# A change to a kernel

A Trainium2 kernel in raw Bass. Each change is traced through the code before it is run; then its result is given, and at the end why.

## The inputs

From the reference program:

~~~python
kernel_name = 'mk_gnn_ffn_d2_gnn_r8_ddf2d8'
~~~

The reference program's inputs, by name, type and shape:

~~~text
x: float32 [1250, 512]
src: int32 [21250]
dst: int32 [21250]
L0_gnn_Wl0: float32 [512, 512]
L0_gnn_bl0: float32 [512]
L0_gnn_Wr0: float32 [512, 512]
L0_gnn_Wl1: float32 [512, 512]
L0_gnn_bl1: float32 [512]
L0_gnn_Wr1: float32 [512, 512]
L0_ffn_w_q: float32 [512, 512]
L0_ffn_keys: float32 [8, 256, 2, 32]
L0_ffn_weight_down_embed: float32 [8192, 512]
L0_ffn_weight_up_embed: float32 [8192, 512]
L1_gnn_W1: float32 [512, 512]
L1_gnn_b1: float32 [512]
L1_gnn_W2: float32 [512, 512]
L1_gnn_b2: float32 [512]
L1_ffn_r_w1: float32 [512, 128]
L1_ffn_r_b1: float32 [128]
L1_ffn_r_w2: float32 [128, 3]
L1_ffn_r_b2: float32 [3]
L1_ffn_wq0: float32 [512, 512]
L1_ffn_wk0: float32 [512, 512]
L1_ffn_wv0: float32 [512, 512]
L1_ffn_wo0: float32 [512, 512]
L1_ffn_wq1: float32 [512, 512]
L1_ffn_wk1: float32 [512, 256]
L1_ffn_wv1: float32 [512, 256]
L1_ffn_wo1: float32 [512, 512]
L1_ffn_wq2: float32 [512, 512]
L1_ffn_wk2: float32 [512, 64]
L1_ffn_wv2: float32 [512, 64]
L1_ffn_wo2: float32 [512, 512]
~~~

## The kernel

This version passes the check below. Parts that the changes do not touch are left out, as marked.

~~~python
from contextlib import ExitStack
import concourse.bass as bass
from concourse import mybir
FP32 = mybir.dt.float32
BF16 = mybir.dt.bfloat16
FP16 = mybir.dt.float16
I32 = mybir.dt.int32
U32 = mybir.dt.uint32
ALU = mybir.AluOpType
ACT = mybir.ActivationFunctionType
X = mybir.AxisListType.X
NODES, D = 1250, 512
ROWS = 125
TILES = NODES // ROWS
FC = D // 128
EDGES = 21250
EROWS = 125
PER = 5
GROUPS = EDGES // (EROWS * PER)
WIN = 46
SLOTS = TILES + 1
WINDOWS = -(-NODES // WIN)
ADJ_W = NODES + WIN
OH_W = NODES + 3
HEADS, DKEY, KEYS, TOPK = 8, 32, 256, 16
GRID = TOPK * TOPK
DHEAD = 64
LN_EPS = 1e-5
BN_SCALE = float(1.0 / (1.0 + 1e-5) ** 0.5)
REPLACED = -3.0e38
TAKEN = -1.0e38
FREE = 1
GELU_A, GELU_C = 0.044715, 0.7978845608028654
KV_OPTS = (8, 4, 1)
SC = [(0, 512), (512, 1024), (1024, NODES)]
TB = [(0, 4), (4, 8), (8, TILES)]
def build(nc, a, out):
    ctx = ExitStack()
    with ctx:
        def sb(name, shape, dt=FP32):
            return ctx.enter_context(nc.sbuf_tensor(name, shape, dt))
        def sem(name):
            return ctx.enter_context(nc.semaphore(name))
        ds = bass.ds
# ... lines 45 to 47 left out
        xs = sb("xs", [128, TILES, D])
        wA = sb("wA", [128, FC, D])
        wB = sb("wB", [128, FC, D])
        wC = sb("wC", [128, FC, D])
        wD = sb("wD", [128, FC, D])
        wdT = sb("wdT", [128, FC, GRID])
        wu = sb("wu", [128, 2, D])
        sim = sb("sim", [128, HEADS, KEYS])
        grid = sb("grid", [128, HEADS, GRID])
        left = sb("left", [128, HEADS, GRID])
        row = sb("row", [128, D])
        colA = sb("colA", [128, FC, ROWS])
        colB = sb("colB", [128, FC, ROWS])
# ... lines 61 to 93 left out
        nmax = sb("nmax", [128, HEADS])
        psum_p = sb("psum_p", [128, HEADS])
        rinv = sb("rinv", [128, HEADS])
        ps = ctx.enter_context(nc.psum_tensor("ps", [128, 8, 512], FP32))
        xsf = xs[:, :, :].rearrange("p t n -> p (t n)")
        EG = EROWS * PER
# ... lines 100 to 119 left out
        def words(t):
            return t[:, :, :].rearrange("p a b -> p (a b)")
# ... lines 122 to 126 left out
        adjf = adj[:, :, :].rearrange("p a b -> p (a b)")
        vals = adjf[:, 0:TILES * D].rearrange("p (t n) -> p t n", n=D)
        probs = [adjf[0:ROWS, 5120 + 1250 * i:6370 + 1250 * i] for i in range(2)]
        probT = [adjf[0:ROWS, 7620 + 1250 * i:8870 + 1250 * i].rearrange("p (t n) -> p t n", n=ROWS) for i in range(2)]
        attn = adjf[0:ROWS, 10120:10632]
        outs = adjf[0:ROWS, 10632:11144]
        regAf = regA[:, :, :].rearrange("p t n -> p (t n)")
        keyT = regAf[:, 0:FC * NODES].rearrange("p (c n) -> p c n", n=NODES)
        x4T = regBf[:, 0:FC * NODES].rearrange("p (c n) -> p c n", n=NODES)
        rw1 = wdT[:, :, 0:128]
        def cols(bank):
            return ps[:, bank, 0:FC * ROWS].rearrange("p (c n) -> p c n", n=ROWS)
        psAgg, psTr, psQ = cols(0), cols(1), cols(3)
        psOut = ps[0:ROWS, 2, :]
# ... lines 141 to 146 left out
        def psS(i, c):
            return ps[0:ROWS, 3 * i + c, 0:SC[c][1] - SC[c][0]]
        def psSall(i):
            return ps[0:ROWS, 3 * i:3 * i + 3, :].rearrange("p a b -> p (a b)")[:, 0:NODES]
        psPT = ps[0:ROWS, 6, :]
        psPV = ps[0:ROWS, 7, :]
# ... lines 153 to 224 left out
        n_aggT = sem("n_aggT")
# ... lines 226 to 228 left out
        x3_done = sem("x3_done")
# ... lines 230 to 232 left out
        x4_tr = sem("x4_tr")
        x4_trT = sem("x4_trT")
# ... lines 235 to 242 left out
        kv_arrived = sem("kv_arrived")
        kv_ready = sem("kv_ready")
        qo_arrived = sem("qo_arrived")
        qo_ready = sem("qo_ready")
        k_cols = sem("k_cols")
        k_k = sem("k_k")
        k_kS = sem("k_kS")
        k_v = sem("k_v")
        k_vS = sem("k_vS")
        a_cols = sem("a_cols")
        a_q = sem("a_q")
        a_qT = sem("a_qT")
        a_s = sem("a_s")
        a_max = sem("a_max")
        a_exp = sem("a_exp")
        a_pt = sem("a_pt")
        a_ptS = sem("a_ptS")
        a_ptS2 = sem("a_ptS2")
        a_pv = sem("a_pv")
        a_dve = sem("a_dve")
        a_norm = sem("a_norm")
        a_otr = sem("a_otr")
        a_oT = sem("a_oT")
        a_o = sem("a_o")
        a_out = sem("a_out")
        stored = sem("stored")
        out_free = sem("out_free")
        FREED = (
# ... lines 271 to 273 left out
            n_aggT, x3_done, x4_tr, x4_trT, k_kS, k_v, k_vS, a_pt, a_ptS, a_ptS2,
            a_exp, a_o, a_out, out_free)
        block = ctx.enter_context(nc.Block())
        def w_view(ap):
            return ap.rearrange("(f p) n -> p f n", p=128)
        @block.sync
        def _(sp):
            sp.dma_start(src_i, a["src"].rearrange("(g e) -> g e", e=EG)).then_inc(edges_in, 16)
            sp.dma_start(dst_i, a["dst"].rearrange("(g e) -> g e", e=EG)).then_inc(edges_in, 16)
            sp.dma_start(regA[0:ROWS, :, :], a["x"].rearrange("(t p) n -> p t n", p=ROWS)).then_inc(x_in, 16)
            for freed in FREED:
                sp.sem_inc(freed, FREE)
            sp.dma_start(wA[:, :, :], w_view(a["Wl0T"])).then_inc(sage0_in, 16)
            sp.dma_start(wB[:, :, :], w_view(a["Wr0T"])).then_inc(sage0_in, 16)
            for i, n in enumerate(("bl0", "bl1", "b2")):
                sp.dma_start(biases[32 * i:32 * i + 1, :], a[n].rearrange("(o n) -> o n", o=1)).then_inc(bias_in, 16)
            sp.dma_start(wC[:, :, :], w_view(a["Wl1T"])).then_inc(sage1_in, 16)
            sp.dma_start(wD[:, :, :], w_view(a["Wr1T"])).then_inc(sage1_in, 16)
            sp.dma_start(wdT[:, :, :], w_view(a["wdT"][:, 0:GRID])).then_inc(expert_in, 16)
            sp.dma_start(wu[:, :, :], a["wu"][0:GRID, :].rearrange("(e p) n -> p e n", p=128)).then_inc(expert_in, 16)
            sp.dma_start(b1c[:, :], a["b1c"]).then_inc(b1_in, 16)
            sp.dma_start(rb1[:, :], a["rb1"].rearrange("(p o) -> p o", o=1)).then_inc(b1_in, 16)
            sp.dma_start(rw2[:, :], a["rw2"]).then_inc(b1_in, 16)
            sp.dma_start(rb2[:, :], a["rb2"].rearrange("(o n) -> o n", o=1)).then_inc(b1_in, 16)
            sp.wait_ge(s0_dense, TILES + FREE)
            sp.dma_start(wA[:, :, :], w_view(a["wq"])).then_inc(peer_in, 16)
            sp.wait_ge(keys_zero, 1)
            for h in range(HEADS):
                b = h % 4
                sp.dma_start(keyb[32 * b:32 * b + 32, h // 4, KEYS * b:KEYS * b + KEYS],
                             a["keysT"][0, h]).then_inc(peer_in, 16)
            with sp.Fori(0, TILES) as t:
                sp.wait_ge(x1_norm, t + FREE)
                sp.dma_start(xres[0:ROWS, :], a["x"].rearrange("(t p) n -> p t n", p=ROWS)[:, ds(t, 1), :]
                             ).then_inc(x_again, 16)
            sp.wait_ge(s1_dense, TILES + FREE)
            sp.dma_start(wC[:, :, :], w_view(a["W1"])).then_inc(gin_in, 16)
            sp.dma_start(wD[:, :, :], w_view(a["W2"])).then_inc(gin_in, 16)
            sp.wait_ge(f_hid, TILES + FREE)
            sp.dma_start(rw1, w_view(a["rw1"])).then_inc(router_in, 16)
            sp.wait_ge(r_sel, 1)
            sel = sp.value_load(seli[0:1, 0:1], min_val=0, max_val=2)
            for i, n_kv in enumerate(KV_OPTS):
                reps = HEADS // n_kv
                with sp.If(sel == i):
                    for w, n in ((wA, "wk"), (wB, "wv")):
                        for f in range(FC):
                            for r in range(reps):
                                dst = w[:, f, :].rearrange("p (k r d) -> p k r d", r=reps, d=DHEAD)[:, :, r, :]
                                sp.dma_start(dst, w_view(a[f"{n}{i}"])[:, f, :].rearrange("p (k d) -> p k d", d=DHEAD)
                                             ).then_inc(kv_arrived, 16)
                    sp.wait_ge(n_dense, TILES)
                    sp.dma_start(wC[:, :, :], w_view(a[f"wq{i}"])).then_inc(qo_arrived, 16)
                    sp.dma_start(wD[:, :, :], w_view(a[f"wo{i}"])).then_inc(qo_arrived, 16)
                    sp.wait_ge(kv_arrived, 16 * 2 * reps * FC)
            sp.sem_inc(kv_ready, 1)
            sp.wait_ge(qo_arrived, 32)
            sp.sem_inc(qo_ready, 1)
            with sp.Fori(0, TILES) as t:
                sp.wait_ge(a_out, t + 1 + FREE)
                sp.dma_start(out.rearrange("(t p) n -> p t n", p=ROWS)[:, ds(t, 1), :], outs).then_inc(stored, 16)
                sp.wait_ge(stored, 16 * t + 16)
                sp.sem_inc(out_free, 1)
            sp.wait_ge(stored, 16 * TILES)
        @block.gpsimd
        def _(g):
            nc.gpsimd.memset(ident[:, :], 0.0).then_inc(consts_set, 1)
            nc.gpsimd.memset(nhalf[:, :], -0.5).then_inc(consts_set, 1)
            nc.gpsimd.memset(ones_b[:, :], 1.0).then_inc(consts_set, 1)
            nc.gpsimd.memset(ones_r[:, :], 1.0).then_inc(consts_set, 1)
            g.wait_ge(consts_set, 4)
            nc.gpsimd.affine_select(out=ident[:, :], in_=ident[:, :], compare_op=ALU.not_equal, fill=1.0, base=0,
# ... lines 346 to 348 left out
            nc.gpsimd.iota(iota_w, pattern=[[1, WIN]], base=0, channel_multiplier=0,
                           allow_small_or_imprecise_dtypes=True).then_inc(iotas_set, 1)
            nc.gpsimd.memset(adjf, 0.0).then_inc(adj_zero, 1)
            def inv_std(n, dve_sem, dve_at, sem_out, b):
                g.wait_ge(dve_sem, dve_at)
                g.nop(nofuse=True)
                nc.gpsimd.tensor_scalar(rstd[0:ROWS, b:b + 1], mv[0:ROWS, b, 1:2], LN_EPS, None, ALU.add
                                        ).then_inc(sem_out, 1)
                g.wait_ge(sem_out, n + 1)
                nc.gpsimd.tensor_tensor(rstd[0:ROWS, b:b + 1], rstd[0:ROWS, b:b + 1], nhalf[0:ROWS, 0:1], ALU.pow
                                        ).then_inc(sem_out, 1)
# ... lines 360 to 413 left out
            def coefficients(t):
                g.wait_ge(b_pS, t + 1 + FREE)
                g.wait_ge(g_done, t + 1 + FREE)
                nc.gpsimd.tensor_tensor(coef[:, :], coef[:, :], gelu[:, :], ALU.mult).then_inc(b_coef, 1)
            def residual2(t):
                g.wait_ge(b_upS, t + 1 + FREE)
                nc.gpsimd.tensor_tensor(xs[0:ROWS, ds(t, 1), :], xs[0:ROWS, ds(t, 1), :], ups[0:ROWS, :].unsqueeze(1),
                                        ALU.add).then_inc(x2_done, 1)
# ... lines 422 to 452 left out
            with g.Fori(0, TILES) as t:
                g.wait_ge(x4_trT, TILES + FREE)
                g.wait_ge(k_v, t + FREE)
                g.nop(nofuse=True)
                nc.gpsimd.tensor_copy(colB[:, :, :], x4T[:, :, ds(t * ROWS, ROWS)]).then_inc(k_cols, 1)
            g.wait_ge(k_v, TILES + FREE)
            with g.Fori(0, TILES) as t:
                g.wait_ge(a_o, t + FREE)
                g.nop(nofuse=True)
                nc.gpsimd.tensor_copy(colB[:, :, :], x4T[:, :, ds(t * ROWS, ROWS)]).then_inc(a_cols, 1)
        @block.scalar
        def _(act):
            with act.Fori(0, TILES) as t:
                act.wait_ge(s0_tr, t + 1 + FREE)
                act.wait_ge(s0_dense, t + FREE)
                nc.scalar.copy(colB[:, :, :], psTr).then_inc(s0_trT, 1)
                act.wait_ge(s0_dense, t + 1 + FREE)
                nc.scalar.activation(regB[0:ROWS, ds(t, 1), :], psOut.unsqueeze(1), ACT.Relu).then_inc(s0_out, 1)
            def rows_T(t):
                act.wait_ge(s1_tr, t + 1)
                act.wait_ge(f_q, t + FREE)
                nc.scalar.copy(colB[:, :, :], psTr).then_inc(s1_trT, 1)
            def front(t):
                act.wait_ge(f_tr, t + 1 + FREE)
# ... lines 477 to 528 left out
            def x4_T(t):
                act.wait_ge(x4_tr, t + 1 + FREE)
                nc.scalar.copy(x4T[:, :, ds(t * ROWS, ROWS)], psTr).then_inc(x4_trT, 1)
# ... lines 532 to 544 left out
            act.wait_ge(r_hid, 1)
            nc.scalar.activation(hidr[:, :], psE[:, 0:1], ACT.Relu, bias=rb1[:, 0:1]).then_inc(r_hidS, 1)
            act.wait_ge(r_dve, 2)
            nc.scalar.activation(rt[0:1, 8:11], rt[0:1, 0:3], ACT.Exp, bias=rt[0:1, 4:5],
                                 accum_out=rt[0:1, 12:13]).then_inc(r_exp, 1)
            with act.Fori(0, TILES) as t:
                act.wait_ge(k_k, t + 1)
                nc.scalar.copy(keyT[:, :, ds(t * ROWS, ROWS)], psQ).then_inc(k_kS, 1)
            with act.Fori(0, TILES) as t:
                act.wait_ge(a_q, t + 1)
                nc.scalar.mul(colA[:, :, :], cols(6), DHEAD ** -0.5).then_inc(a_qT, 1)
                for h in range(HEADS):
                    if h >= 1:
                        act.wait_ge(a_pt, 3 * HEADS * t + 3 * h + FREE)
                        nc.scalar.copy(probT[(h - 1) % 2][:, 8:10, :],
                                       psPT[:, 0:2 * ROWS].rearrange("p (t n) -> p t n", n=ROWS)).then_inc(a_ptS2, 1)
                    act.wait_ge(a_max, HEADS * t + h + 1)
                    nc.scalar.activation(probs[h % 2], psSall(h % 2), ACT.Exp, bias=nmax[0:ROWS, h:h + 1],
                                         accum_out=psum_p[0:ROWS, h:h + 1]).then_inc(a_exp, 1)
                act.wait_ge(a_pt, 3 * HEADS * (t + 1) + FREE)
                nc.scalar.copy(probT[(HEADS - 1) % 2][:, 8:10, :],
                               psPT[:, 0:2 * ROWS].rearrange("p (t n) -> p t n", n=ROWS)).then_inc(a_ptS2, 1)
                act.wait_ge(a_otr, t + 1)
                nc.scalar.copy(colB[:, :, :], cols(6)).then_inc(a_oT, 1)
        @block.vector
        def _(v):
# ... lines 571 to 575 left out
            v.wait_ge(edge_dve, 3)
            nc.vector.tensor_scalar(rel_f, dst_f, bm[:, 0:1], None, ALU.subtract).then_inc(edge_dve, 1)
            v.wait_ge(edge_dve, 4)
            nc.vector.tensor_reduce(bm[:, 1:2], rel_f, X, ALU.max).then_inc(edge_dve, 1)
            v.wait_ge(edge_cols, 1)
            nc.vector.tensor_copy(src_c.rearrange("p g j -> p j g"),
# ... lines 582 to 674 left out
            def mean_T2(t):
                v.wait_ge(f_hid, t + FREE)
                mean_T(t, s1_agg, s1_dense, s1_aggT)
# ... lines 678 to 799 left out
            v.wait_ge(r_dve, 1)
            nc.vector.tensor_reduce(rt[0:1, 4:5], rt[0:1, 0:3], X, ALU.max, negate=True).then_inc(r_dve, 1)
            v.wait_ge(r_exp, 1)
            nc.vector.reciprocal(rt[0:1, 13:14], rt[0:1, 12:13]).then_inc(r_dve, 1)
            v.wait_ge(r_dve, 3)
            nc.vector.tensor_scalar(rt[0:1, 16:19], rt[0:1, 8:11], rt[0:1, 13:14], None, ALU.mult).then_inc(r_dve, 1)
            v.wait_ge(r_dve, 4)
            nc.vector.tensor_reduce(rt[0:1, 20:21], rt[0:1, 16:19], X, ALU.max).then_inc(r_dve, 1)
            v.wait_ge(r_dve, 5)
            nc.vector.tensor_scalar(rt[0:1, 24:27], rt[0:1, 16:19], rt[0:1, 20:21], None, ALU.is_lt).then_inc(r_dve, 1)
            v.wait_ge(r_dve, 6)
            nc.vector.tensor_scalar(rt[0:1, 28:29], rt[0:1, 25:26], 1.0, None, ALU.add).then_inc(r_dve, 1)
            v.wait_ge(r_dve, 7)
            nc.vector.tensor_tensor(seli[0:1, 0:1], rt[0:1, 28:29], rt[0:1, 24:25], ALU.mult).then_inc(r_sel, 1)
            with v.Fori(0, TILES) as t:
                v.wait_ge(k_v, t + 1 + FREE)
                nc.vector.tensor_copy(vals[0:ROWS, ds(t, 1), :], psOut.unsqueeze(1)).then_inc(k_vS, 1)
            def probs_T(t, h, c):
                lo, hi = TB[c]
                v.wait_ge(a_pt, 3 * HEADS * t + 3 * h + c + 1 + FREE)
                nc.vector.tensor_copy(probT[h % 2][:, lo:hi, :],
                                      psPT[:, 0:(hi - lo) * ROWS].rearrange("p (t n) -> p t n", n=ROWS)
                                      ).then_inc(a_ptS, 1)
            with v.Fori(0, TILES) as t:
                for h in range(HEADS):
                    if h >= 1:
                        probs_T(t, h - 1, 0)
                        probs_T(t, h - 1, 1)
                    v.wait_ge(a_s, HEADS * t + h + 1)
                    v.wait_ge(a_exp, HEADS * t + FREE)
                    nc.vector.tensor_reduce(nmax[0:ROWS, h:h + 1], psSall(h % 2), X, ALU.max, negate=True
                                            ).then_inc(a_max, 1)
                probs_T(t, HEADS - 1, 0)
                probs_T(t, HEADS - 1, 1)
                v.wait_ge(a_exp, HEADS * t + HEADS + FREE)
                nc.vector.reciprocal(rinv[0:ROWS, :], psum_p[0:ROWS, :]).then_inc(a_dve, 1)
                v.wait_ge(a_dve, t + 1)
                v.wait_ge(a_pv, HEADS * (t + 1))
                nc.vector.tensor_tensor(attn.rearrange("p (h d) -> p h d", d=DHEAD), psPV.rearrange("p (h d) -> p h d", d=DHEAD),
                                        rinv[0:ROWS, :].unsqueeze(2).broadcast_to([ROWS, HEADS, DHEAD]),
                                        ALU.mult).then_inc(a_norm, 1)
                v.wait_ge(a_o, t + 1 + FREE)
                v.wait_ge(out_free, t + FREE)
                nc.vector.tensor_tensor(outs.unsqueeze(1), ps[0:ROWS, 7, :].unsqueeze(1), xs[0:ROWS, ds(t, 1), :], ALU.add
                                        ).then_inc(a_out, 1)
        @block.tensor
        def _(pe):
# ... lines 847 to 855 left out
            tr(psE[0:1, 2 * PER * GROUPS:(2 * PER + 1) * GROUPS], bm[:, 0:1], idg)
            tr(psE[0:1, (2 * PER + 1) * GROUPS:(2 * PER + 2) * GROUPS], bm[:, 1:2], idg).then_inc(edge_cols, 1)
            def count(b, ohs):
                for t in range(TILES):
# ... lines 860 to 885 left out
            def transpose4(o, x):
                for f in range(FC):
                    last = tr(o[:, f, :], x[:, 128 * f:128 * f + 128], idr)
                return last
            def to_rows(o, lhs, w, start=True, stop=True):
                for f in range(FC):
                    last = mm(o, lhs[:, f, :], w[:, f, :], start=start and f == 0, stop=stop and f == FC - 1)
                return last
            def to_cols(o, w, rhs):
                for c in range(o.shape[1]):
                    for f in range(FC):
                        last = mm(o[:, c, :], w[:, f, 128 * c:128 * c + 128], rhs[:, f, :],
                                  start=f == 0, stop=f == FC - 1)
                return last
            def bias(o, i, stop):
                return mm(o, ones_r[32 * i:32 * i + 1, :], biases[32 * i:32 * i + 1, :], start=False, stop=stop)
# ... lines 902 to 970 left out
            def gin(t):
                pe.wait_ge(n_aggT, t + FREE)
                aggregate(t, regA).then_inc(n_agg, 1)
# ... lines 974 to 1000 left out
            pe.wait_ge(r_hidS, 1)
            mm(psE[0:1, 4:7], hidr[:, :], rw2[:, :], start=True, stop=True).then_inc(r_logit, 1)
            pe.wait_ge(kv_ready, 1)
            with pe.Fori(0, TILES) as t:
                pe.wait_ge(k_cols, t + 1)
                pe.wait_ge(k_kS, t + FREE)
                to_cols(psQ, wA, colB).then_inc(k_k, 1)
                pe.wait_ge(k_vS, t + FREE)
                to_rows(psOut, colB, wB).then_inc(k_v, 1)
            pe.wait_ge(qo_ready, 1)
            pe.wait_ge(k_kS, TILES + FREE)
            pe.wait_ge(k_vS, TILES + FREE)
            def score(t, h, c):
                r = slice(64 * (h % 2), 64 * (h % 2) + 64)
                if c == 0 and h >= 2:
                    pe.wait_ge(a_exp, HEADS * t + h - 1 + FREE)
                last = mm(psS(h % 2, c), colA[r, h // 2, :], keyT[r, h // 2, SC[c][0]:SC[c][1]], start=True, stop=True)
                if c == 2:
                    last.then_inc(a_s, 1)
            def prob_tr(t, h, c):
                lo, hi = TB[c]
                pe.wait_ge(a_exp, HEADS * t + h + 1 + FREE)
                if c == 0:
                    pe.wait_ge(a_ptS2, HEADS * t + h + FREE)
                else:
                    pe.wait_ge(a_ptS, 2 * HEADS * t + 2 * h + c + FREE)
                for k in range(lo, hi):
                    last = tr(psPT[:, ROWS * (k - lo):ROWS * (k - lo + 1)], probs[h % 2][:, ROWS * k:ROWS * (k + 1)], idr)
                last.then_inc(a_pt, 1)
            def prob_v(t, h):
                pe.wait_ge(a_ptS, 2 * HEADS * t + 2 * h + 2 + FREE)
                pe.wait_ge(a_ptS2, HEADS * t + h + 1 + FREE)
                for k in range(TILES):
                    last = mm(psPV[:, DHEAD * h:DHEAD * (h + 1)], probT[h % 2][:, k, :],
                              vals[0:ROWS, k, DHEAD * h:DHEAD * (h + 1)], start=k == 0, stop=k == TILES - 1)
                last.then_inc(a_pv, 1)
            with pe.Fori(0, TILES) as t:
                pe.wait_ge(a_cols, t + 1)
                pe.wait_ge(a_out, t + FREE)
                to_cols(cols(6), wC, colB).then_inc(a_q, 1)
                pe.wait_ge(a_qT, t + 1)
                for c in range(3):
                    score(t, 0, c)
                for h in range(HEADS):
                    for c in range(3):
                        if h + 1 < HEADS:
                            score(t, h + 1, c)
                        prob_tr(t, h, c)
                    if h >= 1:
                        prob_v(t, h - 1)
                prob_v(t, HEADS - 1)
                pe.wait_ge(a_norm, t + 1)
                transpose4(cols(6), attn).then_inc(a_otr, 1)
                pe.wait_ge(a_oT, t + 1)
                to_rows(ps[0:ROWS, 7, :], colB, wD).then_inc(a_o, 1)
def kernel(x, src, dst, L0_gnn_Wl0, L0_gnn_bl0, L0_gnn_Wr0, L0_gnn_Wl1, L0_gnn_bl1, L0_gnn_Wr1, L0_ffn_w_q,
# ... lines 1057 to 1073 left out
    for name, value in given.items():
        v = np.ascontiguousarray(value)
        arrays[f"in_{name}"] = v
        aps[name] = nc.dram_tensor(f"in_{name}", v.shape, mybir.dt.from_np(v.dtype), kind="ExternalInput").ap()
    out = nc.dram_tensor("out_x", (NODES, D), FP32, kind="ExternalOutput").ap()
# ... lines 1079 to 1082 left out
~~~

## The check

Each version is built for the chip and then run in the instruction-level simulator with its race detector on. The run must end, and the outputs must be finite and agree with the reference within bounds. A version can fail by a data race, a semaphore race, a deadlock, NaN or inf, wrong values, a read of memory that it has not written, or a refusal by the build. The simulator fills memory that was never written with NaN and refuses most reads of bytes that still belong to an earlier tile.

## Change 1, to the kernel above

~~~diff
--- before.py
+++ after.py
@@ -32,7 +32,8 @@
 FREE = 1
 GELU_A, GELU_C = 0.044715, 0.7978845608028654
 KV_OPTS = (8, 4, 1)
-SC = [(0, 512), (512, 1024), (1024, NODES)]
+SC = [[(0, 512), (512, 1024), (1024, NODES)], [(286, 798), (798, NODES), (0, 286)]]
+OWN = [(0, 1024), (286, NODES)]
 TB = [(0, 4), (4, 8), (8, TILES)]
 def build(nc, a, out):
     ctx = ExitStack()
@@ -52,9 +53,10 @@
         wD = sb("wD", [128, FC, D])
         wdT = sb("wdT", [128, FC, GRID])
         wu = sb("wu", [128, 2, D])
-        sim = sb("sim", [128, HEADS, KEYS])
-        grid = sb("grid", [128, HEADS, GRID])
-        left = sb("left", [128, HEADS, GRID])
+        work = sb("work", [128, 3, HEADS, KEYS])
+        sim = work[:, 0, :, :]
+        grid = work[:, 1, :, :]
+        left = work[:, 2, :, :]
         row = sb("row", [128, D])
         colA = sb("colA", [128, FC, ROWS])
         colB = sb("colB", [128, FC, ROWS])
@@ -92,7 +94,8 @@
         basei = sb("basei", [1, GROUPS], I32)
         flagi = sb("flagi", [1, 2], I32)
         nmax = sb("nmax", [128, HEADS])
-        psum_p = sb("psum_p", [128, HEADS])
+        psum_p = sb("psum_p", [128, 2, HEADS])
+        psums = sb("psums", [128, HEADS])
         rinv = sb("rinv", [128, HEADS])
         ps = ctx.enter_context(nc.psum_tensor("ps", [128, 8, 512], FP32))
         xsf = xs[:, :, :].rearrange("p t n -> p (t n)")
@@ -118,20 +121,25 @@
             "p (b j w) -> p b j w", b=2, j=PER)
         iota_n = regBf[0:EROWS, 3500:3500 + 640].bitcast(FP16)[:, 0:OH_W]
         def words(t):
-            return t[:, :, :].rearrange("p a b -> p (a b)")
+            return t.rearrange("p a b -> p (a b)")
         oh_src = [[oh_src0[:, j, :] for j in range(PER)],
                   [words((sim, sim, grid, grid, left)[j])[0:EROWS, 640 * (j % 2):640 * (j % 2) + 640].bitcast(BF16)[:, 0:OH_W]
                    for j in range(PER)]]
         rdeg = adj[:, TILES, 0:NODES]
         keyb = wB[:, :, :].rearrange("p a b -> p (a b)").rearrange("p (c n) -> p c n", c=2)
         adjf = adj[:, :, :].rearrange("p a b -> p (a b)")
-        vals = adjf[:, 0:TILES * D].rearrange("p (t n) -> p t n", n=D)
-        probs = [adjf[0:ROWS, 5120 + 1250 * i:6370 + 1250 * i] for i in range(2)]
-        probT = [adjf[0:ROWS, 7620 + 1250 * i:8870 + 1250 * i].rearrange("p (t n) -> p t n", n=ROWS) for i in range(2)]
-        attn = adjf[0:ROWS, 10120:10632]
-        outs = adjf[0:ROWS, 10632:11144]
+        key_h = adjf[:, 0:5000].bitcast(FP16).rearrange("p (h n) -> p h n", n=NODES)
+        key_l = adjf[:, 5000:10000].bitcast(FP16).rearrange("p (h n) -> p h n", n=NODES)
+        probs = [adjf[0:ROWS, 10000 + 1250 * i:11250 + 1250 * i] for i in range(2)]
+        cross = adjf[:, 10000:12500].bitcast(FP16).rearrange("p (c n) -> p c n", n=NODES)
+        attn = adjf[0:ROWS, 12500:13012]
+        outs = adjf[0:ROWS, 13012:13524]
+        vals = work[:, :, :, :].rearrange("p a b c -> p (a b c)")[0:ROWS, 0:TILES * D].bitcast(FP16).rearrange(
+            "p (t s n) -> p t s n", s=2, n=D)
+        probT = [w[0:ROWS, :, :].rearrange("p a b -> p (a b)")[:, 0:1250].bitcast(FP16).rearrange(
+            "p (s t n) -> p s t n", s=2, n=ROWS) for w in (wA, wB)]
         regAf = regA[:, :, :].rearrange("p t n -> p (t n)")
-        keyT = regAf[:, 0:FC * NODES].rearrange("p (c n) -> p c n", n=NODES)
+        query = regAf[:, 0:5000].bitcast(FP16).rearrange("p (h n) -> p h n", n=NODES)
         x4T = regBf[:, 0:FC * NODES].rearrange("p (c n) -> p c n", n=NODES)
         rw1 = wdT[:, :, 0:128]
         def cols(bank):
@@ -144,11 +152,10 @@
         psUp = ps[0:ROWS, 7, :]
         psAdj = [ps[:, i, 0:SLOTS * WIN].rearrange("p (s w) -> p s w", w=WIN) for i in range(2)]
         psE = ps[:, 2, :]
-        def psS(i, c):
-            return ps[0:ROWS, 3 * i + c, 0:SC[c][1] - SC[c][0]]
-        def psSall(i):
-            return ps[0:ROWS, 3 * i:3 * i + 3, :].rearrange("p a b -> p (a b)")[:, 0:NODES]
-        psPT = ps[0:ROWS, 6, :]
+        psf = ps[0:ROWS, :, :].rearrange("p a b -> p (a b)")
+        def psScore(i):
+            return psf[:, NODES * i:NODES * (i + 1)]
+        psTP = [ps[0:ROWS, 5 + i, :] for i in range(2)]
         psPV = ps[0:ROWS, 7, :]
         x_in = sem("x_in")
         edges_in = sem("edges_in")
@@ -246,34 +253,64 @@
         qo_ready = sem("qo_ready")
         k_cols = sem("k_cols")
         k_k = sem("k_k")
-        k_kS = sem("k_kS")
+        k_high = sem("k_high")
+        k_low = sem("k_low")
+        k_q = sem("k_q")
+        q_high = sem("q_high")
+        q_low = sem("q_low")
         k_v = sem("k_v")
-        k_vS = sem("k_vS")
-        a_cols = sem("a_cols")
-        a_q = sem("a_q")
-        a_qT = sem("a_qT")
-        a_s = sem("a_s")
+        v_high = sem("v_high")
+        v_low = sem("v_low")
+        crossed = sem("crossed")
+        a_score = sem("a_score")
         a_max = sem("a_max")
         a_exp = sem("a_exp")
-        a_pt = sem("a_pt")
-        a_ptS = sem("a_ptS")
-        a_ptS2 = sem("a_ptS2")
+        a_tr = sem("a_tr")
+        tr_act = sem("tr_act")
+        tr_dve = sem("tr_dve")
         a_pv = sem("a_pv")
-        a_dve = sem("a_dve")
+        a_inv = sem("a_inv")
         a_norm = sem("a_norm")
-        a_otr = sem("a_otr")
-        a_oT = sem("a_oT")
-        a_o = sem("a_o")
-        a_out = sem("a_out")
         stored = sem("stored")
         out_free = sem("out_free")
         FREED = (
             adj_added, s0_aggT, s0_tr, s0_trT, s0_dense, s0_out, s1_aggT, s1_dense,
             x1_norm, f_tr, f_trT, f_q, f_qT, f_simS, f_hid, f_hidT, p_top, p_grid,
             p_exp, p_weight, p_diag, b_p, b_pS, b_up, b_upS, g_done, x2_done,
-            n_aggT, x3_done, x4_tr, x4_trT, k_kS, k_v, k_vS, a_pt, a_ptS, a_ptS2,
-            a_exp, a_o, a_out, out_free)
+            n_aggT, x3_done, x4_tr, x4_trT, k_high, k_low, q_high, q_low, k_v, v_high, v_low,
+            tr_dve, out_free)
         block = ctx.enter_context(nc.Block())
+        def turns(t, h):
+            out_ = ["probs"] * 3 if (h >= 2 or not first(t)) and (not last_(t) or h < 2) else []
+            if not first(t) and h == 3:
+                out_ = out_ + ["attnT"]
+            if not first(t) and h == 4:
+                out_ = out_ + ["out"]
+            return out_
+        def first(t):
+            return isinstance(t, int) and t == 0
+        def last_(t):
+            return isinstance(t, int) and t == TILES
+        def turn(t, h, n):
+            kinds = [k for h_ in range(HEADS) for k in turns(1, h_)]
+            if first(t):
+                at, base = sum(len(turns(0, h_)) for h_ in range(h)) + n, 0
+                kinds = ["probs"] * (3 * HEADS - 6)
+                act = dve = max(at - 1, 0)
+                return at, at, act, dve
+            at = sum(len(turns(1, h_)) for h_ in range(h)) + n
+            if last_(t):
+                at = sum(len(turns(TILES, h_)) for h_ in range(h)) + n
+                kinds = [k for h_ in range(HEADS) for k in turns(TILES, h_)]
+            seq = ["probs", "probs"] + kinds
+            act = sum(k != "out" for k in seq[:at + 1]) - 2
+            dve = sum(k != "attnT" for k in seq[:at + 1]) - 2
+            n0, a0 = 3 * HEADS - 6, 3 * HEADS - 6
+            return at, n0 + (t - 1) * (3 * HEADS + 2) + at, a0 + (t - 1) * (3 * HEADS + 1) + act, \
+                a0 + (t - 1) * (3 * HEADS + 1) + dve
+        def OUT_DVE(t):
+            seq = [k for h_ in range(5) for k in turns(1, h_)]
+            return 3 * HEADS - 6 + t * (3 * HEADS + 1) + sum(k != "attnT" for k in seq)
         def w_view(ap):
             return ap.rearrange("(f p) n -> p f n", p=128)
         @block.sync
@@ -318,19 +355,33 @@
                 with sp.If(sel == i):
                     for w, n in ((wA, "wk"), (wB, "wv")):
                         for f in range(FC):
-                            for r in range(reps):
-                                dst = w[:, f, :].rearrange("p (k r d) -> p k r d", r=reps, d=DHEAD)[:, :, r, :]
-                                sp.dma_start(dst, w_view(a[f"{n}{i}"])[:, f, :].rearrange("p (k d) -> p k d", d=DHEAD)
-                                             ).then_inc(kv_arrived, 16)
+                            dst = w[:, f, :].rearrange("p (k r d) -> p k r d", r=reps, d=DHEAD)
+                            rows_ = w_view(a[f"{n}{i}"])[:, f, :].rearrange("p (k d) -> p k d", d=DHEAD)
+                            sp.dma_start(dst, rows_.unsqueeze(2).broadcast_to([128, n_kv, reps, DHEAD])
+                                         ).then_inc(kv_arrived, 16)
                     sp.wait_ge(n_dense, TILES)
                     sp.dma_start(wC[:, :, :], w_view(a[f"wq{i}"])).then_inc(qo_arrived, 16)
                     sp.dma_start(wD[:, :, :], w_view(a[f"wo{i}"])).then_inc(qo_arrived, 16)
-                    sp.wait_ge(kv_arrived, 16 * 2 * reps * FC)
+            sp.wait_ge(kv_arrived, 16 * 2 * FC)
             sp.sem_inc(kv_ready, 1)
             sp.wait_ge(qo_arrived, 32)
             sp.sem_inc(qo_ready, 1)
+            for part in range(2):
+                n = TILES // 2 * (part + 1)
+                at = slice(NODES // 2 * part, NODES // 2 * (part + 1))
+                sp.wait_ge(k_high, n + FREE)
+                sp.wait_ge(k_low, n + FREE)
+                for k in (key_h, key_l):
+                    kk = k.rearrange("p (c e) n -> p e c n", e=2)
+                    sp.dma_start(kk[64:128, 0, :, at], kk[0:64, 0, :, at]).then_inc(crossed, 16)
+                    sp.dma_start(kk[0:64, 1, :, at], kk[64:128, 1, :, at]).then_inc(crossed, 16)
+                sp.wait_ge(q_high, n + FREE)
+                sp.wait_ge(q_low, n + FREE)
+                qq = query.rearrange("p (c e) n -> p e c n", e=2)
+                sp.dma_start(qq[64:128, 0, :, at], cross[0:64, :, at]).then_inc(crossed, 16)
+                sp.dma_start(qq[0:64, 1, :, at], cross[64:128, :, at]).then_inc(crossed, 16)
             with sp.Fori(0, TILES) as t:
-                sp.wait_ge(a_out, t + 1 + FREE)
+                sp.wait_ge(tr_dve, OUT_DVE(t) + FREE)
                 sp.dma_start(out.rearrange("(t p) n -> p t n", p=ROWS)[:, ds(t, 1), :], outs).then_inc(stored, 16)
                 sp.wait_ge(stored, 16 * t + 16)
                 sp.sem_inc(out_free, 1)
@@ -450,16 +501,11 @@
                     inv_std(4 * u + 2 * b, ln3_dve, 4 * u + 2 * (b + 1), ln3_rstd, b)
             with g.Fori(0, TILES) as t:
                 inv_std(2 * t, x4_dve, 2 * t + 2, x4_rstd, 0)
+            g.wait_ge(x4_trT, TILES + FREE)
             with g.Fori(0, TILES) as t:
-                g.wait_ge(x4_trT, TILES + FREE)
                 g.wait_ge(k_v, t + FREE)
                 g.nop(nofuse=True)
                 nc.gpsimd.tensor_copy(colB[:, :, :], x4T[:, :, ds(t * ROWS, ROWS)]).then_inc(k_cols, 1)
-            g.wait_ge(k_v, TILES + FREE)
-            with g.Fori(0, TILES) as t:
-                g.wait_ge(a_o, t + FREE)
-                g.nop(nofuse=True)
-                nc.gpsimd.tensor_copy(colB[:, :, :], x4T[:, :, ds(t * ROWS, ROWS)]).then_inc(a_cols, 1)
         @block.scalar
         def _(act):
             with act.Fori(0, TILES) as t:
@@ -547,25 +593,61 @@
             act.wait_ge(r_dve, 2)
             nc.scalar.activation(rt[0:1, 8:11], rt[0:1, 0:3], ACT.Exp, bias=rt[0:1, 4:5],
                                  accum_out=rt[0:1, 12:13]).then_inc(r_exp, 1)
+            kk = key_h.rearrange("p (c e) n -> p e c n", e=2)
+            qq = query.rearrange("p (c e) n -> p e c n", e=2)
             with act.Fori(0, TILES) as t:
+                at = ds(t * ROWS, ROWS)
                 act.wait_ge(k_k, t + 1)
-                nc.scalar.copy(keyT[:, :, ds(t * ROWS, ROWS)], psQ).then_inc(k_kS, 1)
-            with act.Fori(0, TILES) as t:
-                act.wait_ge(a_q, t + 1)
-                nc.scalar.mul(colA[:, :, :], cols(6), DHEAD ** -0.5).then_inc(a_qT, 1)
+                nc.scalar.copy(kk[0:64, 0, :, at], psQ[0:64, :, :])
+                nc.scalar.copy(kk[64:128, 1, :, at], psQ[64:128, :, :]).then_inc(k_high, 1)
+                act.wait_ge(k_q, t + 1)
+                nc.scalar.mul(qq[0:64, 0, :, at], psTr[0:64, :, :], DHEAD ** -0.5)
+                nc.scalar.mul(cross[64:128, :, at], psTr[64:128, :, :], DHEAD ** -0.5).then_inc(q_high, 1)
+                act.wait_ge(k_v, t + 1 + FREE)
+                nc.scalar.copy(vals[:, ds(t, 1), 0, :], psOut.unsqueeze(1)).then_inc(v_high, 1)
+            def exp_head(t, h):
+                n = HEADS * t + h
+                act.wait_ge(a_max, n + 1)
+                if h == 0 and not first(t):
+                    act.wait_ge(a_inv, 2 * t)
+                for i, (lo, hi) in enumerate((SC[h % 2][2], OWN[h % 2])):
+                    nc.scalar.activation(probs[h % 2][:, lo:hi], psScore(h % 2)[:, lo:hi], ACT.Exp,
+                                         bias=nmax[0:ROWS, h:h + 1], accum_out=psum_p[0:ROWS, i, h:h + 1]
+                                         ).then_inc(a_exp, 1)
+            def act_turn(t, h, n, kind):
+                _, number, *_ = turn(t, h, n)
+                if kind == "out":
+                    return
+                act.wait_ge(a_tr, number + 1)
+                bank = turn(t, h, n)[0] % 2
+                if kind == "attnT":
+                    nc.scalar.copy(colB[:, :, :], cols(5 + bank)).then_inc(tr_act, 1)
+                    return
+                lo, hi = TB[n]
+                if n == 0:
+                    i = HEADS * t + h - 2
+                    if not (first(t) and h < 4):
+                        act.wait_ge(a_pv, i - 1)
+                nc.scalar.copy(probT[h % 2][:, 0, lo:hi, :],
+                               psTP[bank][:, 0:(hi - lo) * ROWS].rearrange("p (t n) -> p t n", n=ROWS)
+                               ).then_inc(tr_act, 1)
+            def act_step(t, h):
+                kinds = turns(t, h)
+                if kinds:
+                    act_turn(t, h, 0, kinds[0])
+                if not first(t) and h == 0:
+                    exp_head(t - 1, HEADS - 1)
+                elif h >= 1 and not last_(t):
+                    exp_head(t, h - 1)
+                for n in range(1, len(kinds)):
+                    act_turn(t, h, n, kinds[n])
+            for h in range(HEADS):
+                act_step(0, h)
+            with act.Fori(1, TILES) as t:
                 for h in range(HEADS):
-                    if h >= 1:
-                        act.wait_ge(a_pt, 3 * HEADS * t + 3 * h + FREE)
-                        nc.scalar.copy(probT[(h - 1) % 2][:, 8:10, :],
-                                       psPT[:, 0:2 * ROWS].rearrange("p (t n) -> p t n", n=ROWS)).then_inc(a_ptS2, 1)
-                    act.wait_ge(a_max, HEADS * t + h + 1)
-                    nc.scalar.activation(probs[h % 2], psSall(h % 2), ACT.Exp, bias=nmax[0:ROWS, h:h + 1],
-                                         accum_out=psum_p[0:ROWS, h:h + 1]).then_inc(a_exp, 1)
-                act.wait_ge(a_pt, 3 * HEADS * (t + 1) + FREE)
-                nc.scalar.copy(probT[(HEADS - 1) % 2][:, 8:10, :],
-                               psPT[:, 0:2 * ROWS].rearrange("p (t n) -> p t n", n=ROWS)).then_inc(a_ptS2, 1)
-                act.wait_ge(a_otr, t + 1)
-                nc.scalar.copy(colB[:, :, :], cols(6)).then_inc(a_oT, 1)
+                    act_step(t, h)
+            for h in range(HEADS):
+                act_step(TILES, h)
         @block.vector
         def _(v):
             v.wait_ge(edges_in, 32)
@@ -811,37 +893,80 @@
             nc.vector.tensor_scalar(rt[0:1, 28:29], rt[0:1, 25:26], 1.0, None, ALU.add).then_inc(r_dve, 1)
             v.wait_ge(r_dve, 7)
             nc.vector.tensor_tensor(seli[0:1, 0:1], rt[0:1, 28:29], rt[0:1, 24:25], ALU.mult).then_inc(r_sel, 1)
+            kl = key_l.rearrange("p (c e) n -> p e c n", e=2)
+            kk = key_h.rearrange("p (c e) n -> p e c n", e=2)
+            qq = query.rearrange("p (c e) n -> p e c n", e=2)
             with v.Fori(0, TILES) as t:
-                v.wait_ge(k_v, t + 1 + FREE)
-                nc.vector.tensor_copy(vals[0:ROWS, ds(t, 1), :], psOut.unsqueeze(1)).then_inc(k_vS, 1)
-            def probs_T(t, h, c):
-                lo, hi = TB[c]
-                v.wait_ge(a_pt, 3 * HEADS * t + 3 * h + c + 1 + FREE)
-                nc.vector.tensor_copy(probT[h % 2][:, lo:hi, :],
-                                      psPT[:, 0:(hi - lo) * ROWS].rearrange("p (t n) -> p t n", n=ROWS)
-                                      ).then_inc(a_ptS, 1)
-            with v.Fori(0, TILES) as t:
+                at = ds(t * ROWS, ROWS)
+                v.wait_ge(k_high, t + 1 + FREE)
+                nc.vector.tensor_tensor(kl[0:64, 0, :, at], psQ[0:64, :, :], kk[0:64, 0, :, at], ALU.subtract)
+                nc.vector.tensor_tensor(kl[64:128, 1, :, at], psQ[64:128, :, :], kk[64:128, 1, :, at], ALU.subtract
+                                        ).then_inc(k_low, 1)
+                v.wait_ge(q_high, t + 1 + FREE)
+                nc.vector.scalar_tensor_tensor(cross[0:64, :, at], psTr[0:64, :, :], DHEAD ** -0.5,
+                                               qq[0:64, 0, :, at], ALU.mult, ALU.subtract)
+                nc.vector.scalar_tensor_tensor(qq[64:128, 1, :, at], psTr[64:128, :, :], DHEAD ** -0.5,
+                                               cross[64:128, :, at], ALU.mult, ALU.subtract).then_inc(q_low, 1)
+                v.wait_ge(v_high, t + 1 + FREE)
+                nc.vector.tensor_tensor(vals[:, ds(t, 1), 1, :], psOut.unsqueeze(1), vals[:, ds(t, 1), 0, :],
+                                        ALU.subtract).then_inc(v_low, 1)
+            def max_head(t, h):
+                n = HEADS * t + h
+                v.wait_ge(a_score, n + 1)
+                if not first(t):
+                    v.wait_ge(a_exp, 2 * (HEADS * (t - 1) + h + 1))
+                nc.vector.tensor_reduce(nmax[0:ROWS, h:h + 1], psScore(h % 2), X, ALU.max, negate=True
+                                        ).then_inc(a_max, 1)
+            def dve_turn(t, h, n, kind):
+                place, number, act_n, _ = turn(t, h, n)
+                bank = place % 2
+                if kind == "attnT":
+                    return
+                if kind == "out":
+                    v.wait_ge(a_tr, number + 1)
+                    v.wait_ge(out_free, t - 1 + FREE)
+                    nc.vector.tensor_tensor(outs.unsqueeze(1), psTP[bank].unsqueeze(1), xs[0:ROWS, ds(t - 1, 1), :],
+                                            ALU.add).then_inc(tr_dve, 1)
+                    return
+                lo, hi = TB[n]
+                v.wait_ge(tr_act, taken_act(t, h, n) + 1)
+                nc.vector.tensor_tensor(probT[h % 2][:, 1, lo:hi, :],
+                                        psTP[bank][:, 0:(hi - lo) * ROWS].rearrange("p (t n) -> p t n", n=ROWS),
+                                        probT[h % 2][:, 0, lo:hi, :], ALU.subtract).then_inc(tr_dve, 1)
+            def taken_act(t, h, n):
+                if first(t):
+                    return turn(t, h, n)[0]
+                k = [x for h_ in range(h) for x in turns(t if last_(t) else 1, h_)] + turns(t if last_(t) else 1, h)[:n]
+                return 3 * HEADS - 6 + (t - 1) * (3 * HEADS + 1) + sum(x != "out" for x in k)
+            def dve_step(t, h):
+                kinds = turns(t, h)
+                if not first(t) and h == 0:
+                    max_head(t - 1, HEADS - 1)
+                elif h >= 1 and not last_(t):
+                    max_head(t, h - 1)
+                for n, kind in enumerate(kinds):
+                    dve_turn(t, h, n, kind)
+                if not first(t) and h == 0:
+                    v.wait_ge(a_exp, 2 * HEADS * t)
+                    nc.vector.tensor_tensor(psums[0:ROWS, :], psum_p[0:ROWS, 0, :], psum_p[0:ROWS, 1, :], ALU.add
+                                            ).then_inc(a_inv, 1)
+                if not first(t) and h == 1:
+                    v.wait_ge(a_inv, 2 * t - 1)
+                    nc.vector.reciprocal(rinv[0:ROWS, :], psums[0:ROWS, :]).then_inc(a_inv, 1)
+                if not first(t) and h == 2:
+                    v.wait_ge(a_inv, 2 * t)
+                    v.wait_ge(a_pv, HEADS * t)
+                    nc.vector.tensor_tensor(attn.rearrange("p (h d) -> p h d", d=DHEAD),
+                                            psPV.rearrange("p (h d) -> p h d", d=DHEAD),
+                                            rinv[0:ROWS, :].unsqueeze(2).broadcast_to([ROWS, HEADS, DHEAD]),
+                                            ALU.mult).then_inc(a_norm, 1)
+            for h in range(HEADS):
+                dve_step(0, h)
+            with v.Fori(1, TILES) as t:
                 for h in range(HEADS):
-                    if h >= 1:
-                        probs_T(t, h - 1, 0)
-                        probs_T(t, h - 1, 1)
-                    v.wait_ge(a_s, HEADS * t + h + 1)
-                    v.wait_ge(a_exp, HEADS * t + FREE)
-                    nc.vector.tensor_reduce(nmax[0:ROWS, h:h + 1], psSall(h % 2), X, ALU.max, negate=True
-                                            ).then_inc(a_max, 1)
-                probs_T(t, HEADS - 1, 0)
-                probs_T(t, HEADS - 1, 1)
-                v.wait_ge(a_exp, HEADS * t + HEADS + FREE)
-                nc.vector.reciprocal(rinv[0:ROWS, :], psum_p[0:ROWS, :]).then_inc(a_dve, 1)
-                v.wait_ge(a_dve, t + 1)
-                v.wait_ge(a_pv, HEADS * (t + 1))
-                nc.vector.tensor_tensor(attn.rearrange("p (h d) -> p h d", d=DHEAD), psPV.rearrange("p (h d) -> p h d", d=DHEAD),
-                                        rinv[0:ROWS, :].unsqueeze(2).broadcast_to([ROWS, HEADS, DHEAD]),
-                                        ALU.mult).then_inc(a_norm, 1)
-                v.wait_ge(a_o, t + 1 + FREE)
-                v.wait_ge(out_free, t + FREE)
-                nc.vector.tensor_tensor(outs.unsqueeze(1), ps[0:ROWS, 7, :].unsqueeze(1), xs[0:ROWS, ds(t, 1), :], ALU.add
-                                        ).then_inc(a_out, 1)
+                    dve_step(t, h)
+            for h in range(HEADS):
+                dve_step(TILES, h)
         @block.tensor
         def _(pe):
             mm, tr = nc.tensor.matmul, nc.tensor.transpose
@@ -1001,58 +1126,89 @@
             pe.wait_ge(r_hidS, 1)
             mm(psE[0:1, 4:7], hidr[:, :], rw2[:, :], start=True, stop=True).then_inc(r_logit, 1)
             pe.wait_ge(kv_ready, 1)
+            pe.wait_ge(qo_ready, 1)
             with pe.Fori(0, TILES) as t:
+                xt = x4T[:, :, ds(t * ROWS, ROWS)]
+                pe.wait_ge(k_low, t + FREE)
+                to_cols(psQ, wA, xt).then_inc(k_k, 1)
+                pe.wait_ge(q_low, t + FREE)
+                to_cols(psTr, wC, xt).then_inc(k_q, 1)
                 pe.wait_ge(k_cols, t + 1)
-                pe.wait_ge(k_kS, t + FREE)
-                to_cols(psQ, wA, colB).then_inc(k_k, 1)
-                pe.wait_ge(k_vS, t + FREE)
+                pe.wait_ge(v_low, t + FREE)
                 to_rows(psOut, colB, wB).then_inc(k_v, 1)
-            pe.wait_ge(qo_ready, 1)
-            pe.wait_ge(k_kS, TILES + FREE)
-            pe.wait_ge(k_vS, TILES + FREE)
+            pe.wait_ge(crossed, 16 * 12)
+            pe.wait_ge(v_low, TILES + FREE)
             def score(t, h, c):
-                r = slice(64 * (h % 2), 64 * (h % 2) + 64)
-                if c == 0 and h >= 2:
-                    pe.wait_ge(a_exp, HEADS * t + h - 1 + FREE)
-                last = mm(psS(h % 2, c), colA[r, h // 2, :], keyT[r, h // 2, SC[c][0]:SC[c][1]], start=True, stop=True)
+                if c == 0 and not (first(t) and h < 2):
+                    pe.wait_ge(a_exp, 2 * (HEADS * t + h - 1))
+                if c == 2 and not (first(t) and h < 1):
+                    pe.wait_ge(a_exp, 2 * (HEADS * t + h - 1) + 1)
+                lo, hi = SC[h % 2][c]
+                o = psScore(h % 2)[:, lo:hi]
+                q = query[:, h, ds(t * ROWS, ROWS)]
+                mm(o, q, key_h[:, h, lo:hi], start=True, stop=False)
+                last = mm(o, q, key_l[:, h, lo:hi], start=False, stop=True)
                 if c == 2:
-                    last.then_inc(a_s, 1)
-            def prob_tr(t, h, c):
-                lo, hi = TB[c]
-                pe.wait_ge(a_exp, HEADS * t + h + 1 + FREE)
-                if c == 0:
-                    pe.wait_ge(a_ptS2, HEADS * t + h + FREE)
+                    last.then_inc(a_score, 1)
+            def pe_turn(t, h, n, kind):
+                place, number, act_n, dve_n = turn(t, h, n)
+                bank = place % 2
+                if not (first(t) and place < 2):
+                    pe.wait_ge(tr_act, act_n)
+                    pe.wait_ge(tr_dve, dve_n + FREE)
+                if kind == "attnT":
+                    pe.wait_ge(a_norm, t)
+                    transpose4(cols(5 + bank), attn).then_inc(a_tr, 1)
+                elif kind == "out":
+                    pe.wait_ge(tr_act, attn_taken(t))
+                    to_rows(psTP[bank], colB, wD).then_inc(a_tr, 1)
                 else:
-                    pe.wait_ge(a_ptS, 2 * HEADS * t + 2 * h + c + FREE)
-                for k in range(lo, hi):
-                    last = tr(psPT[:, ROWS * (k - lo):ROWS * (k - lo + 1)], probs[h % 2][:, ROWS * k:ROWS * (k + 1)], idr)
-                last.then_inc(a_pt, 1)
-            def prob_v(t, h):
-                pe.wait_ge(a_ptS, 2 * HEADS * t + 2 * h + 2 + FREE)
-                pe.wait_ge(a_ptS2, HEADS * t + h + 1 + FREE)
+                    lo, hi = TB[n]
+                    if n == 0:
+                        pe.wait_ge(a_exp, 2 * (HEADS * t + h - 1))
+                    for k in range(lo, hi):
+                        last = tr(psTP[bank][:, ROWS * (k - lo):ROWS * (k - lo + 1)],
+                                  probs[h % 2][:, ROWS * k:ROWS * (k + 1)], idr)
+                    last.then_inc(a_tr, 1)
+            def attn_taken(t):
+                k = [x for h_ in range(4) for x in turns(t if last_(t) else 1, h_)]
+                return 3 * HEADS - 6 + (t - 1) * (3 * HEADS + 1) + sum(x != "out" for x in k)
+            def taken_by_dve(t, h):
+                if first(t):
+                    return sum(len(turns(0, h_)) for h_ in range(h + 1))
+                k = [x for h_ in range(h + 1) for x in turns(t if last_(t) else 1, h_)]
+                return 3 * HEADS - 6 + (t - 1) * (3 * HEADS + 1) + sum(x != "attnT" for x in k)
+            def prob_v(t, h, step_t, step_h):
+                pe.wait_ge(tr_dve, (taken_by_dve(step_t, step_h - 1) if step_h else taken_before(step_t)) + FREE)
+                if h == 0 and not first(t):
+                    pe.wait_ge(a_norm, t)
                 for k in range(TILES):
-                    last = mm(psPV[:, DHEAD * h:DHEAD * (h + 1)], probT[h % 2][:, k, :],
-                              vals[0:ROWS, k, DHEAD * h:DHEAD * (h + 1)], start=k == 0, stop=k == TILES - 1)
+                    for i in range(2):
+                        for j in range(2):
+                            last = mm(psPV[:, DHEAD * h:DHEAD * (h + 1)], probT[h % 2][:, i, k, :],
+                                      vals[:, k, j, DHEAD * h:DHEAD * (h + 1)],
+                                      start=k == i == j == 0, stop=k == TILES - 1 and i == j == 1)
                 last.then_inc(a_pv, 1)
-            with pe.Fori(0, TILES) as t:
-                pe.wait_ge(a_cols, t + 1)
-                pe.wait_ge(a_out, t + FREE)
-                to_cols(cols(6), wC, colB).then_inc(a_q, 1)
-                pe.wait_ge(a_qT, t + 1)
-                for c in range(3):
-                    score(t, 0, c)
+            def taken_before(t):
+                return 3 * HEADS - 6 + (t - 1) * (3 * HEADS + 1)
+            def pe_step(t, h):
+                kinds = turns(t, h)
+                for c in range(max(3, len(kinds))):
+                    if c < 3 and not last_(t):
+                        score(t, h, c)
+                    if c < len(kinds):
+                        pe_turn(t, h, c, kinds[c])
+                if h < 3 and not first(t):
+                    prob_v(t - 1, h + 5, t, h)
+                elif h >= 3 and not last_(t):
+                    prob_v(t, h - 3, t, h)
+            for h in range(HEADS):
+                pe_step(0, h)
+            with pe.Fori(1, TILES) as t:
                 for h in range(HEADS):
-                    for c in range(3):
-                        if h + 1 < HEADS:
-                            score(t, h + 1, c)
-                        prob_tr(t, h, c)
-                    if h >= 1:
-                        prob_v(t, h - 1)
-                prob_v(t, HEADS - 1)
-                pe.wait_ge(a_norm, t + 1)
-                transpose4(cols(6), attn).then_inc(a_otr, 1)
-                pe.wait_ge(a_oT, t + 1)
-                to_rows(ps[0:ROWS, 7, :], colB, wD).then_inc(a_o, 1)
+                    pe_step(t, h)
+            for h in range(HEADS):
+                pe_step(TILES, h)
 def kernel(x, src, dst, L0_gnn_Wl0, L0_gnn_bl0, L0_gnn_Wr0, L0_gnn_Wl1, L0_gnn_bl1, L0_gnn_Wr1, L0_ffn_w_q,
            L0_ffn_keys, L0_ffn_weight_down_embed, L0_ffn_weight_up_embed, L1_gnn_W1, L1_gnn_b1, L1_gnn_W2,
            L1_gnn_b2, L1_ffn_r_w1, L1_ffn_r_b1, L1_ffn_r_w2, L1_ffn_r_b2, L1_ffn_wq0, L1_ffn_wk0, L1_ffn_wv0,
~~~

### Trace

1. The hunks in diff order.
   - SC becomes two chunk tables; OWN is added.
   - `work` [128,3,8,256] replaces sim, grid and left. `psum_p` gains a second plane, and `psums` is new.
   - key_h, key_l, cross, probs, attn and outs lie in adj; vals in work; probT in wA and wB; query in regA.
   - `psScore(i)` packs two heads in PSUM words 0:2500. psTP is banks 5 and 6, psPV bank 7.
   - Semaphores are new (k_high, k_low, k_q, q_high, q_low, v_high, v_low, crossed, a_score, a_tr, tr_act, tr_dve, a_inv), and `turns`/`turn`/`OUT_DVE` count a_tr, tr_act and tr_dve.
   - SP: one broadcast DMA per (w, f), the moved kv wait, 12 crossing DMAs, and the store waits on tr_dve.
   - Pool: the a_cols loop goes.
   - ACT, DVE and PE: key/query/value splitting, then a pipelined step (t, h) with a peeled first and last row.

2. Space and views. Added words per partition are 8 + 8, or 64 bytes. adj holds 11·1296 = 14256 words, and outs ends at 13524. vals needs 5120 of 6144 words; probT needs 1250 of 2048; query needs 5000 of 5120. All fit.

3. DMA counts. Each option issues 2·FC = 8 DMAs, and `sp.wait_ge(kv_arrived, 16 * 2 * FC)` asks for 128. The destination (k r d) with the source broadcast over r puts kv head k in slots k·reps+r, as before. The crossings are 2·(4+2) = 12, and PE waits `16 * 12` = 192. Exact.

4. Does the split hold the right halves? Even head: query rows 0:64 high, rows 64:128 from cross[0:64], low; key_h is the high part in both halves. Odd head: qq[64:128,1] low, rows 0:64 from cross[64:128], high. The two matmuls sum (high+low)·(kh+kl). Each DVE subtraction has one PSUM input and one SBUF input, within the one-PSUM-input rule on the Trainium skill's PSUM page.

5. Projection order. PE waits `k_low, t + FREE` before rewriting psQ, and DVE makes that after k_high, so both readers are done. psTr and psOut are guarded alike by q_low and v_low. probs overlays cross, but an exp needs a_max, which needs a_score, which follows PE's crossed wait. The lines ordering x4T before the router are left out; the direct x4T read follows kv_ready, which follows r_sel, but its link to x4_trT is not shown.

6. Can the packed scores collide in bank 2? Head 0 takes words 0:1250 (banks 0, 1, 2 up to 226). Head 1 takes 1250:2500; its chunks are 1536:2048 (bank 3), 2048:2500 (bank 4) and 1250:1536 (bank 2). No matmul crosses a bank. Chunk 2 of head h waits `2 * (HEADS * t + h - 1) + 1`, the first exp of head h-1, which reads exactly the bank 2 piece. The second exp reads OWN, outside bank 2. Closed by that wait.

7. First row, t = 0. Turns exist for h = 2..7, three each, 18 in all. At step (0,2) PE turn 0 waits a_exp ≥ 2, head 0's exps. PE turn 2 waits tr_act ≥ 1 and tr_dve ≥ 1+1. ACT takes turn 0, runs exp_head(0,1), then takes turns 1 and 2. DVE runs max_head(0,1) first, then its turns. Step 4 on ACT waits a_pv ≥ 1, from prob_v(0,0) at PE step 3. The row finishes with tr_act = 18.

8. Step (1,0). DVE: max_head(0,7) waits a_exp ≥ 0 and a_score ≥ 8, then three turns, then `v.wait_ge(a_exp, 2 * HEADS * t)` = 16, then the sum; a_inv = 1. ACT: turn 0, exp_head(0,7) (h = 7, so no a_inv wait), turns 1 and 2; tr_act = 21, a_exp = 16. Passes.

9. Step (1,1): who raises a_inv to 2, and when? ACT's act_step takes `act_turn(t, h, 0, kinds[0])`, so tr_act = 22. It then calls exp_head(1, 0). There `if h == 0 and not first(t): act.wait_ge(a_inv, 2 * t)` asks for a_inv ≥ 2. Turns 1 and 2 come only after this call, in the `for n in range(1, len(kinds))` loop.

10. DVE at the same step runs max_head(1,0), then all of `for n, kind in enumerate(kinds): dve_turn(...)`, and only then, under `h == 1`, the reciprocal that makes a_inv = 2. turns(1,1) is three "probs", because t is symbolic in the Fori and so neither first nor last.
    - Turn 0: taken_act = 18 + 0 + 3 = 21, waits 22, met.
    - Turn 1: taken_act = 18 + 3 + 1 = 22, waits tr_act ≥ 23.
    
    The 23rd tr_act increment is ACT's copy of turn 1, which stands behind exp_head(1,0).

11. Can another increment break this? tr_act is absent from FREED, and only ACT's `.then_inc(tr_act, 1)` lines raise it, so it stays at 22. a_inv is absent from FREED too; its two increments are DVE's sum and reciprocal, so it stays at 1. ACT and DVE each issue in program order, so neither passes its wait. PE then stops at score(1,1,2), which wants a_exp ≥ 17. The cycle depends on no timing: ACT waits on DVE's reciprocal, and DVE's turn 1 waits on ACT's turn 1 copy.

12. Remaining places, briefly. The sum itself already ends the reads of psum_p at a_inv = 2t-1, but the ACT wait names 2t. PE's attnT and out turns and the store lie beyond step (1,1) and are never reached. probT reuse is held by a_pv, and colB by PE's own order.

13. Weighing. Nothing printed before step (1,1) shows a race or an illegal operand. The ACT/DVE cycle at t = 1, h = 1 is met on every schedule, so the forecast is a hang in the second row of attention.

Verdict before the run: it deadlocks (chance of passing: 3 in 100).

### Result

The version deadlocked.

~~~text
DeadlockException: Deadlock detected!
simulate(): machine quiescent with 14 timeline(s) still parked — deadlock:
  Core 0: DVE waits for ACT, ACT waits for DVE.
  The program has branches, so an instruction said to be still to come may never run.
  Core 0: DVE is stuck at I-2097 (TensorTensor, kernel.py:933): tr_act (Sem209) is 22 and must be >= 23. ACT I-871 (TensorCopy, kernel.py:631) adds 1 on each pass of its loop, and ACT is stuck in that loop at I-900; 31 more instructions would add to it.
  Core 0: ACT is stuck at I-900 (Activation, kernel.py:614): a_inv (Sem212) is 1 and must be >= 2. DVE I-2078 (TensorTensor, kernel.py:951) adds 1 on each pass of its loop, and DVE is stuck in that loop at I-2097; 3 more instructions would add to it.
  Core 0: PL is stuck at I-4531 (EventSemaphore): barrier_
~~~

## Trying a fix

Steps 9 to 11 found it: ACT wants a_inv 2, DVE wants tr_act 23. Only the sum's count, 2t-1, need protect psum_p. `OUT_DVE` has a like fault: tile 9 waits 260, yet tr_dve ends at 251, since row TILES makes 7 DVE increments, not 16.

~~~diff
--- before.py
+++ after.py
@@ -310,5 +310,5 @@
                 a0 + (t - 1) * (3 * HEADS + 1) + dve
         def OUT_DVE(t):
-            seq = [k for h_ in range(5) for k in turns(1, h_)]
+            seq = [k for h_ in range(5) for k in turns(TILES if last_(t + 1) else 1, h_)]
             return 3 * HEADS - 6 + t * (3 * HEADS + 1) + sum(k != "attnT" for k in seq)
         def w_view(ap):
@@ -381,9 +381,12 @@
                 sp.dma_start(qq[64:128, 0, :, at], cross[0:64, :, at]).then_inc(crossed, 16)
                 sp.dma_start(qq[0:64, 1, :, at], cross[64:128, :, at]).then_inc(crossed, 16)
-            with sp.Fori(0, TILES) as t:
+            def store(t):
                 sp.wait_ge(tr_dve, OUT_DVE(t) + FREE)
                 sp.dma_start(out.rearrange("(t p) n -> p t n", p=ROWS)[:, ds(t, 1), :], outs).then_inc(stored, 16)
                 sp.wait_ge(stored, 16 * t + 16)
                 sp.sem_inc(out_free, 1)
+            with sp.Fori(0, TILES - 1) as t:
+                store(t)
+            store(TILES - 1)
             sp.wait_ge(stored, 16 * TILES)
         @block.gpsimd
@@ -610,5 +613,5 @@
                 act.wait_ge(a_max, n + 1)
                 if h == 0 and not first(t):
-                    act.wait_ge(a_inv, 2 * t)
+                    act.wait_ge(a_inv, 2 * t - 1)
                 for i, (lo, hi) in enumerate((SC[h % 2][2], OWN[h % 2])):
                     nc.scalar.activation(probs[h % 2][:, lo:hi], psScore(h % 2)[:, lo:hi], ACT.Exp,
~~~

The sum raises a_inv to 2t-1 at the end of DVE's step (t, 0), before exp_head(t, 0), so the cycle opens and psum_p stays guarded; the reciprocal's increment follows the counted one. The peeled store waits 250 + FREE, which row TILES reaches. The attnT, out and final-row counts recount correctly. The risks left are a race or values in the later rows, which have never run; a pass is likelier than not. Chance of passing: 80 in 100.

The patched version passed the check.

The pass confirms that the three hunks together remove the row-1 cycle and let the last store finish; no run tested either fault's mend alone, and the patched version was not run on a chip. The patch cures both faults and adds no order: the first exponentials of a row need no longer follow the reciprocal. Nothing of the change is given up. The last `sp.sem_inc(out_free, 1)` has no waiter, which is harmless.

## Why change 1 failed

The rule is from the code and the Trainium skill's PSUM page together: ScalarE and VectorE queues are strict FIFO, so a wait on either must not name an increment that stands behind work needing that engine's later instructions. A chip would hang too (not run).

Before the change, `psum_p` was guarded without such a wait. DVE issued the reciprocal that read it before the next row's `a_max`, and ACT's exponentials waited for that.

The second fault is in no message, since the run stopped before it; it follows from the counts. Its rule is that a wait in a loop must, on every pass, ask for a count that the run still reaches. Before the change the store waited on `a_out`, raised once per tile in every row. `tr_dve` counts turns of several kinds, and row TILES has fewer of them. Peeling the last store makes `t` an integer, so `OUT_DVE` can count `turns(TILES, h_)`.

The trace in hindsight. The forecast was right. Steps 9 to 11 decided it, and their counts match the message exactly. Step 12 set the store aside as "never reached" without counting it, and so missed the last store's unreachable count; the patched version does not have it. Step 12 did see that `2t-1` already ends the reads, which is the repair. The sizes of adj and regA in step 2 rest on left-out lines. Step 5 left open the link from `x4_trT` to the direct x4T read; the deadlocked run got past those reads with no race reported, and the patched version keeps those lines and passed.

To carry over. When a loop is software-pipelined over several engines, run the first symbolic row by hand. Check that each wait names only the increment it needs, and that the increment does not sit behind work the waiting engine must still do; then compare the last row's wait counts with the final totals.
